# A change to a kernel

A Trainium2 kernel in raw Bass. Each change is traced through the code before it is run; then its result is given, and at the end why.

## The inputs

From the reference program:

~~~python
kernel_name = 'mk_macaron_d2_jaxref_r8_d2c130'
~~~

The reference program's inputs, by name, type and shape:

~~~text
L0_attn_x: float32 [8, 512, 128]
L0_attn_W_in: float32 [400, 128]
L0_attn_conv_w: float32 [384, 4]
L0_attn_conv_b: float32 [384]
L0_attn_A_param: float32 [16]
L0_attn_dt_bias: float32 [16]
L0_attn_W_out: float32 [128, 128]
L0_ffn_w_gate: float32 [8, 128]
L0_ffn_W1: float32 [8, 128, 512]
L0_ffn_b1: float32 [8, 512]
L0_ffn_W2: float32 [8, 512, 128]
L0_ffn_b2: float32 [8, 128]
L1_attn_W_q: float32 [128, 128]
L1_attn_W_k: float32 [128, 128]
L1_attn_W_v: float32 [128, 128]
L1_ffn_wqkv: float32 [2, 128, 1536]
L1_ffn_q_scale: float32 [2, 64]
L1_ffn_k_scale: float32 [2, 64]
L1_ffn_wo: float32 [2, 512, 128]
L1_ffn_ln_g: float32 [2, 128]
L1_ffn_ln_b: float32 [2, 128]
L1_ffn_w1: float32 [2, 128, 682]
L1_ffn_b1: float32 [2, 682]
L1_ffn_w2: float32 [2, 341, 128]
L1_ffn_b2: float32 [2, 128]
~~~

## The kernel

This version passes the check below. Parts that the changes do not touch are left out, as marked.

~~~python
import math
from contextlib import ExitStack
import numpy as np
import concourse.bass as bass
from concourse import mybir
F32 = mybir.dt.float32
F32R = mybir.dt.float32r
BF16 = mybir.dt.bfloat16
ALU = mybir.AluOpType
ACT = mybir.ActivationFunctionType
AX = mybir.AxisListType
P = 128
NB = 8
T = 512
TT = T // P
NE = 8
HC = 4
NH = 16
NS = 8
CHUNK = 64
WIN = 64
NW = T // WIN
HP = 4
NHD = 8
DH = 64
HID = 341
MC = 3
MW = 114
LN_EPS = 1e-5
MASKED = -1e30
TOP = 2
HALVES = 2
NH_SEQ = NB // HALVES
CAP = NH_SEQ * T
# ... lines 35 to 48 stand in the diff
    pe.matmul(out, wh, xh, start=start, stop=False)
    pe.matmul(out, wl, xh, start=False, stop=False)
    return pe.matmul(out, wh, xl, start=False, stop=stop)
START = 1
class Phase(ExitStack):
    def __init__(self, nc):
        super().__init__()
        self.nc, self.sems, self.from_zero = nc, [], []
        self.callback(self.clear)
    def sem(self, name):
        self.sems.append(self.nc.alloc_semaphore(name=name))
        return self.sems[-1]
    def zero_sem(self, name):
        self.from_zero.append(self.nc.alloc_semaphore(name=name))
        return self.from_zero[-1]
    def block(self):
        engines = (self.nc.tensor, self.nc.scalar, self.nc.vector, self.nc.gpsimd)
        for i, s in enumerate(self.sems):
            engines[i % len(engines)].sem_inc(s, START)
        self.nc.all_engine_barrier()
        return self.enter_context(self.nc.Block())
    def clear(self):
        if self.sems:
            self.nc.clear_and_free_semaphores(self.sems + self.from_zero)
            self.nc.all_engine_barrier()
class Mem:
    pass
def seq(t, b):
    return t[:, bass.ds(b * T, T)]
def split_weights(dve, pairs, sem, count):
    for raw, hi, lo in pairs:
        dve.tensor_copy(hi, raw).then_inc(sem, 1)
        count += 1
        dve.wait_ge(sem, count)
        dve.tensor_tensor(lo, raw, hi, ALU.subtract).then_inc(sem, 1)
        count += 1
    return count
def load_phase(nc, m, w, x_in, consts, x_sorted):
    with Phase(nc) as c:
        PART = 2
        raw1 = c.enter_context(nc.sbuf_tensor("raw_w1", [P, NE, T], F32))
        raw2 = c.enter_context(nc.sbuf_tensor("raw_w2", [P, NE, HC, P], F32))
        raw_low = c.enter_context(nc.sbuf_tensor("raw_low", [P, P], F32))
        low_in, blanked, spare_out = c.sem("low_in"), c.sem("blanked"), c.sem("spare_out")
        parts = [slice(e, e + PART) for e in range(0, NE, PART)]
        w1_in = [c.sem(f"w1_in{i}") for i in range(len(parts))]
        w2_in = [c.sem(f"w2_in{i}") for i in range(len(parts))]
        rest_in, steps = c.sem("moe_rest_in"), c.sem("moe_split_steps")
        xin = c.enter_context(nc.sbuf_tensor("x_tokens", [P, NB * TT, P], F32))
        consts_in = c.sem("consts_in")
        x_tokens_in = c.sem("x_tokens_in")
        turned = c.sem("x_turned")
        stored = c.sem("x_stored")
        made = c.sem("load_made")
        block = c.enter_context(nc.Block())
        @block.sync
        def _(sp):
            sp.dma_start(m.ident[:], consts["ident"]).then_inc(consts_in, 16)
            sp.dma_start(xin[:], x_in.rearrange("b (t p) d -> p (b t) d", p=P)).then_inc(x_tokens_in, 16)
            sp.dma_start(m.center[:], consts["center"]).then_inc(consts_in, 16)
            sp.dma_start(w.gate[:], consts["gate_t"]).then_inc(rest_in, 16)
            sp.dma_start(m.before[:], consts["before"]).then_inc(rest_in, 16)
            sp.dma_start(m.base0[:], consts["base0"]).then_inc(rest_in, 16)
            sp.dma_start(m.steps[:], consts["steps"]).then_inc(rest_in, 16)
            sp.dma_start(raw_low[:], consts["low"]).then_inc(low_in, 16)
            sp.dma_start(w.b2[:], consts["b2_flat"].to_broadcast([P, NE * P])).then_inc(rest_in, 16)
            sp.dma_start(w.b1[:], consts["b1_flat"].to_broadcast([P, NE * T])).then_inc(rest_in, 16)
            sp.wait_ge(blanked, 2)
            for h in range(HALVES):
                lo = h * HSTRIDE + NE * REGION
                sp.dma_start(x_sorted[lo:lo + REGION, :].rearrange("(s p) d -> p s d", p=P),
                             m.blank[:].unsqueeze(1).to_broadcast([P, REGION // P, P])).then_inc(spare_out, 16)
# ... lines 121 to 145 left out
        def _(pe):
            pe.wait_ge(consts_in, 32)
            pe.wait_ge(x_tokens_in, 16)
            for b in range(NB):
                if b >= 2:
                    pe.wait_ge(stored, b - 1)
                for t in range(TT):
                    tr = pe.transpose(m.ps[:, b % 2, t * P:(t + 1) * P], xin[:, b * TT + t, :], m.ident[:])
                tr.then_inc(turned, 1)
# ... lines 155 to 159 left out
def store_phase(nc, m, out):
    with Phase(nc) as c:
# ... lines 162 to 168 left out
        def _(pe):
            for b in range(NB):
                if b >= 2:
                    pe.wait_ge(ready, b - 1)
                for t in range(TT):
                    col = b * T + t * P
                    tr = pe.transpose(m.ps[:, b % 2, t * P:(t + 1) * P], m.x[:, col:col + P], m.ident[:])
                tr.then_inc(turned, 1)
# ... lines 177 to 188 left out
class Norm:
    def __init__(self, nc, c, m, name, cb, vb, shift=False, switch=False):
        self.m, self.cb, self.vb, self.shift, self.switch = m, cb, vb, shift, switch
        sb = lambda n: c.enter_context(nc.sbuf_tensor(f"{name}_{n}", [P, T], F32))
        self.xs, self.sq, self.rstd, self.out = sb("xs"), sb("sq"), sb("rstd"), sb("xn")
        sem = lambda n: c.sem(f"{name}_{n}")
# ... lines 195 to 197 left out
    def start(self, eng):
        if self.shift:
            eng.memset(self.xs[P // 2:, 0:1], 0.0).then_inc(self.zeroed, 1)
            eng.wait_ge(self.zeroed, START + 1)
    def take(self, eng, n, src, b, after=None):
        eng.wait_ge(self.centred, START + n)
        if self.shift:
            eng.tensor_copy(self.xs[:P // 2, :], src[:P // 2, bass.ds(b * T, T)]).then_inc(self.taken, 1)
            eng.tensor_copy(self.xs[P // 2:, 1:], src[P // 2:, bass.ds(b * T, T - 1)]).then_inc(self.taken, 1)
        else:
            eng.tensor_copy(self.xs[:], seq(src, b)).then_inc(self.taken, 1)
    def centre(self, pe, n, src=None):
# ... lines 210 to 212 left out
        pe.matmul(self.m.ps[:, self.cb, :], self.m.center[:], self.xs[:] if src is None else src, start=True,
# ... lines 214 to 234 left out
def held(nc, engine, table, lo, n, top):
    return nc.values_load_multi_w_load_instructions(
        table[0:1, bass.ds(lo, n)], engines=(engine,), min_val=0, max_val=top,
        skip_runtime_bounds_check_because="the table is made of counts that the shapes bound")[1]
def dispatch_phase(nc, m, app, w, route, x_sorted, y_sorted):
    WAYS = 2
    LB, XB, PB = 4, [5, 6], 7
    with Phase(nc) as c:
        name = f"moe{app}d"
        sb = lambda n, s, d=F32: c.enter_context(nc.sbuf_tensor(f"{name}_{n}", s, d))
        sem = lambda n: c.sem(f"{name}_{n}")
# ... lines 246 to 255 left out
        past, spent = sb("past", [P, HTILE + AFTER, NE]), sb("spent", [P, HTILE + AFTER, NE])
        owner, skipped, row = sb("owner", [P, HTILE + AFTER]), sb("skipped", [P, HTILE + AFTER]), sb("row", [P, HTILE + AFTER])
# ... lines 258 to 263 left out
        def _(pe):
            def tokens(n):
# ... lines 266 to 273 left out
                for t in range(TT):
                    tr = pe.transpose(m.ps[:, XB[n % 2], t * P:(t + 1) * P], xn[:, n % 2, t * P:(t + 1) * P], m.ident[:])
                tr.then_inc(xt_turned, 1)
# ... lines 277 to 297 left out
        def _(act):
            act.preload_act_table_set(EXP_LN)
            for b in range(NB + 2):
                if b < NB:
                    lns[b % WAYS].square(act, b // WAYS)
                if 1 <= b <= NB:
                    lns[(b - 1) % WAYS].scale(act, (b - 1) // WAYS)
                if b >= 2:
                    n = b - 2
                    act.wait_ge(peeled, START + n + 1)
                    act.activation(gate[:], gate[:], ACT.Exp).then_inc(exped, 1)
                    act.wait_ge(xt_turned, START + n + 1)
                    act.activation(route.xt[:, n, :, :].rearrange("q t d -> q (t d)"), m.ps[:, XB[n % 2], :],
                                   ACT.Copy).then_inc(xt_kept, 1)
        @block.vector
        def _(dve):
            count = [0]
            def step(ins_, wait=True):
                ins_.then_inc(chain, 1)
                count[0] += 1
                if wait:
                    dve.wait_ge(chain, START + count[0])
            def gates(n):
                l3 = m.ps[:, LB, :TT * NE].rearrange("p (t e) -> p t e", e=NE)
                dve.wait_ge(logits_done, START + n + 1)
                step(dve.tensor_reduce(peak[:], l3, AX.X, ALU.max))
                dve.tensor_tensor(gate[:], l3, peak[:].unsqueeze(2).to_broadcast([P, TT, NE]),
                                  ALU.subtract).then_inc(peeled, 1)
            def select(n):
                a = gate[:].unsqueeze(2).to_broadcast([P, TT, NE, NE])
                z = gate[:].unsqueeze(3).to_broadcast([P, TT, NE, NE])
                dve.wait_ge(exped, START + n + 1)
                step(dve.tensor_reduce(total[:], gate[:], AX.X, ALU.add), False)
                step(dve.tensor_tensor(more[:], a, z, ALU.is_gt), False)
                step(dve.tensor_tensor(ties[:], a, z, ALU.is_ge))
                step(dve.reciprocal(rtotal[:], total[:]), False)
                step(dve.tensor_tensor(ties[:], ties[:], m.before[:].unsqueeze(1).to_broadcast([P, TT, NE, NE]), ALU.mult))
                step(dve.tensor_tensor(more[:], more[:], ties[:], ALU.max))
                step(dve.tensor_reduce(rank[:], more[:], AX.X, ALU.add))
                dve.wait_ge(ranked, START + n)
                dve.tensor_scalar(chosen[:], rank[:], float(TOP), None, ALU.is_lt).then_inc(selected, 1)
                for k in range(TOP):
                    step(dve.tensor_scalar(picked[:, k, :, :], rank[:], float(k), None, ALU.is_equal), k == TOP - 1)
                step(dve.tensor_tensor(got[:], picked[:], gate[:].unsqueeze(1).to_broadcast([P, TOP, TT, NE]), ALU.mult))
                step(dve.tensor_reduce(gsum[:], got[:], AX.X, ALU.add))
                step(dve.scalar_tensor_tensor(out=route.share[:, n, :, :], in0=gsum[:], scalar=0.5,
                                              in1=rtotal[:].unsqueeze(1).to_broadcast([P, TOP, TT]), op0=ALU.mult, op1=ALU.mult))
            def positions(n):
                p3 = m.ps[:, PB, :TT * NE].rearrange("p (t e) -> p t e", e=NE)
                dve.wait_ge(ranked, START + n + 1)
                step(dve.tensor_tensor(pos[:], p3, base[:].unsqueeze(1).to_broadcast([P, TT, NE]), ALU.add))
                dve.tensor_tensor(base[:], m.ps[:, PB, TT * NE:(TT + 1) * NE], base[:], ALU.add).then_inc(placed, 1)
                step(dve.tensor_tensor(got[:], picked[:], pos[:].unsqueeze(1).to_broadcast([P, TOP, TT, NE]), ALU.mult))
                step(dve.tensor_reduce(place[:], got[:], AX.X, ALU.add))
                dve.tensor_copy(route.index[:, n, :, :], place[:]).then_inc(indexed, 1)
                dve.wait_ge(placed, START + n + 1)
            def table(h):
                one, size = slice(0, 1), HTILE + (AFTER if h == HALVES - 1 else 0)
                tile_no = m.steps[one, CAP // P:CAP // P + size]
                dve.tensor_copy(tails[:, h, :], base[one]).then_inc(tailed, 1)
                step(dve.tensor_tensor(filled[one], base[one], m.base0[one, h, :], ALU.subtract))
                step(dve.tensor_tensor(over[one], filled[one].unsqueeze(2).to_broadcast([1, NE, CAP // P]),
                                       m.steps[one, :CAP // P].unsqueeze(1).to_broadcast([1, NE, CAP // P]), ALU.is_gt))
                step(dve.tensor_reduce(tiles[one], over[one], AX.X, ALU.add))
                step(dve.tensor_tensor(prior[one], m.before[one], tiles[one].unsqueeze(1).to_broadcast([1, NE, NE]), ALU.mult))
                step(dve.tensor_reduce(ends[one], prior[one], AX.X, ALU.add))
                step(dve.tensor_tensor(ends[one], ends[one], tiles[one], ALU.add))
                step(dve.tensor_tensor(past[one, :size], ends[one].unsqueeze(1).to_broadcast([1, size, NE]),
                                       tile_no.unsqueeze(2).to_broadcast([1, size, NE]), ALU.is_le))
                step(dve.tensor_reduce(owner[one, :size], past[one, :size], AX.X, ALU.add), False)
                step(dve.tensor_tensor(spent[one, :size], past[one, :size], tiles[one].unsqueeze(1).to_broadcast([1, size, NE]), ALU.mult))
                step(dve.tensor_reduce(skipped[one, :size], spent[one, :size], AX.X, ALU.add))
                step(dve.tensor_tensor(row[one, :size], tile_no, skipped[one, :size], ALU.subtract))
                step(dve.tensor_scalar(row[one, :size], row[one, :size], float(P), float(h * HSTRIDE), ALU.mult, ALU.add))
                step(dve.scalar_tensor_tensor(out=row[one, :size], in0=owner[one, :size], scalar=float(REGION),
                                              in1=row[one, :size], op0=ALU.mult, op1=ALU.add))
                lo = h * HTILE + GROUP
                step(dve.tensor_copy(route.rows[:, lo:lo + size], row[one, :size]), False)
                step(dve.tensor_scalar(owner[one, :size], owner[one, :size], float(NE - 1), None, ALU.min))
                step(dve.tensor_copy(route.owner[:, lo:lo + size], owner[one, :size]))
            step(dve.memset(route.owner[:, :GROUP], 0), False)
            step(dve.memset(route.rows[:, :GROUP], 0), False)
            step(dve.tensor_copy(base[:], m.base0[:, 0, :]))
            for b in range(NB + 3):
                if 1 <= b <= NB:
                    if b - 1 >= 2:
                        dve.wait_ge(xt_turned, START + b - 2)
                    lns[(b - 1) % WAYS].norm(dve, (b - 1) // WAYS, xn[:, (b - 1) % 2, :])
                if 2 <= b <= NB + 1:
                    gates(b - 2)
                if b >= 3:
                    positions(b - 3)
                    if (b - 3) % NH_SEQ == NH_SEQ - 1:
                        h = (b - 3) // NH_SEQ
                        table(h)
                        if h + 1 < HALVES:
                            step(dve.tensor_copy(base[:], m.base0[:, h + 1, :]))
                if 2 <= b <= NB + 1:
                    select(b - 2)
        @block.gpsimd
        def _(pool):
            for n in range(NH_SEQ):
                pool.wait_ge(xt_kept, START + n + 1)
                pool.wait_ge(indexed, START + n + 1)
                for t in range(TT):
                    for k in range(TOP):
                        pool.indirect_dma_start(
                            x_sorted[:, :], bass.IndirectOffsetOnAxis(ap=route.index[:, n, k, t:t + 1], axis=0),
                            route.xt[:, n, t, :], None).then_inc(scattered, 16)
                    if t % BURST == BURST - 1:
                        pool.wait_ge(scattered, 16 * TOP * (TT * n + t + 1))
        if app == 0:
            @block.sync
            def _(sp):
                wide = y_sorted.rearrange("(p f c r) d -> f p c (r d)", p=P, f=FILL, r=WIDE)
                for f in range(FILL):
                    sp.dma_start(wide[f], m.x[:, NB * T:NB * T + WIDE * P].unsqueeze(1).to_broadcast([P, ROWS // P // FILL // WIDE, WIDE * P])).then_inc(m.y_blank, 16)
                for h in range(HALVES):
                    sp.wait_ge(tailed, START + h + 1)
                    at = held(nc, mybir.EngineType.SP, tails[:, h, :], 0, NE, ROWS - P)
                    for e in range(NE):
                        sp.dma_start(x_sorted[bass.ds(at[e], P), :], m.blank[:]).then_inc(blank_out, 16)
# ... lines 420 to 460 stand in the diff
                pe.wait_ge(gl_done, START + ROUND * i + q - 1)
                for k in range(HC):
                    tr = pe.transpose(m.ps[:, GB[q % 2], k * P:(k + 1) * P], g[:, q % 2, k, :], m.ident[:])
                tr.then_inc(g_turned, 1)
            def down(i, q, e):
                pe.wait_ge(gl_done, START + ROUND * i + q + 1)
                pe.wait_ge(y_done, START + ROUND * i + q - 1)
                bank = m.ps[:, YB[q % 2], :]
                flat = w.w2[:].rearrange("p e k s d -> p (e k s d)")
                for k in range(HC):
                    at = lambda n: flat[:, bass.ds(e * (HC * 2 * P) + k * 2 * P, n)]
                    pe.matmul(bank[:, :2 * P], gh[:, q % 2, k, :], at(2 * P), start=k == 0, stop=False)
                    mm = pe.matmul(bank[:, :P], gl[:, q % 2, k, :], at(P), start=False, stop=k == HC - 1)
                mm.then_inc(down_done, 1)
            def round_of(i, first=False):
# ... lines 476 to 485 stand in the diff
                        down(i, q - 3, es[q - 3 + GROUP])
            turn_x(0, 0)
            round_of(0, first=True)
            with pe.Fori(0, NR - 1) as b:
                round_of(b + 1)
            es = held(nc, mybir.EngineType.PE, route.owner, NTILE, GROUP, NE - 1)
            turn_g(NR - 1, ROUND - 2)
            down(NR - 1, ROUND - 3, es[GROUP - 3])
            turn_g(NR - 1, ROUND - 1)
            down(NR - 1, ROUND - 2, es[GROUP - 2])
            down(NR - 1, ROUND - 1, es[GROUP - 1])
# ... lines 497 to 503 stand in the diff
                act.wait_ge(g_turned, START + ROUND * i + q - 1)
                act.activation(g[:, q % 2, :, :].rearrange("p k d -> p (k d)"), pre[:, q % 2, :], ACT.Gelu).then_inc(gelued, 1)
            def upper(i, q):
                act.wait_ge(g_turned, START + ROUND * i + q + 1)
                act.wait_ge(down_done, START + ROUND * i + q - 1)
                act.activation(gh[:, q % 2, :, :].rearrange("p k d -> p (k d)"), m.ps[:, GB[q % 2], :],
# ... lines 510 to 519 stand in the diff
            act.preload_act_table_set(GELU)
            keep_x(0, 0)
            round_of(0, first=True)
            with act.Fori(0, NR - 1) as b:
                round_of(b + 1)
            upper(NR - 1, ROUND - 2)
            upper(NR - 1, ROUND - 1)
# ... lines 527 to 533 stand in the diff
                dve.wait_ge(up_done, START + ROUND * i + q + 1)
                dve.wait_ge(gelued, START + ROUND * i + q - 1)
                dve.tensor_tensor(pre[:, q % 2, :], m.ps[:, UB[q % 2], :], w.b1[:, bass.ds(e * T, T)], ALU.add).then_inc(biased, 1)
            def lower(i, q):
                dve.wait_ge(gh_done, START + ROUND * i + q + 1)
                dve.tensor_tensor(gl[:, q % 2, :, :].rearrange("p k d -> p (k d)"), m.ps[:, GB[q % 2], :],
# ... lines 540 to 559 stand in the diff
            round_of(0, first=True)
            with dve.Fori(0, NR - 1) as b:
                round_of(b + 1)
            es = held(nc, mybir.EngineType.DVE, route.owner, NTILE, GROUP, NE - 1)
            keep_y(NR - 1, ROUND - 4, es[0])
            lower(NR - 1, ROUND - 2)
            keep_y(NR - 1, ROUND - 3, es[1])
            lower(NR - 1, ROUND - 1)
            keep_y(NR - 1, ROUND - 2, es[2])
            keep_y(NR - 1, ROUND - 1, es[3])
        @block.gpsimd
        def _(pool):
            for n in range(NH_SEQ, NB):
                for t in range(TT):
                    for k in range(TOP):
                        pool.indirect_dma_start(
                            x_sorted[:, :], bass.IndirectOffsetOnAxis(ap=route.index[:, n, k, t:t + 1], axis=0),
# ... lines 577 to 584 stand in the diff
                        pool.indirect_dma_start(
                            route.yg[:, n, k, t, :], None, y_sorted[:, :],
                            bass.IndirectOffsetOnAxis(ap=route.index[:, n, k, t:t + 1], axis=0)).then_inc(gathered, 16)
                    if t % BURST == BURST - 1:
                        pool.wait_ge(gathered, 16 * TOP * (TT * n + t + 1))
        @block.sync
        def _(sp):
# ... lines 592 to 625 stand in the diff
        sb = lambda n, s: c.enter_context(nc.sbuf_tensor(f"{name}_{n}", s, F32))
        sem = lambda n: c.sem(f"{name}_{n}")
        acc = sb("acc", [P, 2, TT, P])
        first_done, summed, turned, x_done = sem("first_done"), sem("summed"), sem("turned"), sem("x_done")
        y_in = [c.zero_sem(f"{name}_y_in{n}") for n in range(NH_SEQ, NB)]
        block = c.block()
        @block.gpsimd
        def _(pool):
            for n in range(NH_SEQ, NB):
                for t in range(TT):
                    for k in range(TOP):
                        pool.indirect_dma_start(
                            route.yg[:, n, k, t, :], None, y_sorted[:, :],
                            bass.IndirectOffsetOnAxis(ap=route.index[:, n, k, t:t + 1], axis=0)).then_inc(y_in[n - NH_SEQ], 16)
        @block.vector
        def _(dve):
            def add(n):
                dve.wait_ge(turned, START + n + 1)
                xb = m.x[:, n * T:(n + 1) * T]
                dve.tensor_tensor(xb, m.ps[:, n % 2, :], xb, ALU.add).then_inc(x_done, 1)
            for n in range(NB):
                if n >= NH_SEQ:
                    dve.wait_ge(y_in[n - NH_SEQ], 16 * TOP * TT)
                if n >= 2:
                    dve.wait_ge(turned, START + n - 1)
                for t in range(TT):
                    dve.tensor_scalar(acc[:, n % 2, t, :], route.yg[:, n, 0, t, :], route.share[:, n, 0, t:t + 1], None,
                                      ALU.mult).then_inc(first_done, 1)
                for t in range(TT):
                    dve.wait_ge(first_done, START + TT * n + t + 1)
                    dve.scalar_tensor_tensor(out=acc[:, n % 2, t, :], in0=route.yg[:, n, 1, t, :],
                                             scalar=route.share[:, n, 1, t:t + 1], in1=acc[:, n % 2, t, :], op0=ALU.mult,
                                             op1=ALU.add).then_inc(summed, 1)
                if n >= 1:
                    add(n - 1)
            add(NB - 1)
        @block.tensor
        def _(pe):
            for n in range(NB):
                pe.wait_ge(summed, START + TT * (n + 1))
                if n >= 2:
                    pe.wait_ge(x_done, START + n - 1)
                for t in range(TT):
                    tr = pe.transpose(m.ps[:, n % 2, t * P:(t + 1) * P], acc[:, n % 2, t, :], m.ident[:])
                tr.then_inc(turned, 1)
def moe_route(nc, c):
    route = Mem()
    sb = lambda n, s, d=F32: c.enter_context(nc.sbuf_tensor(f"route_{n}", s, d))
    route.index, route.share = sb("index", [P, NB, TOP, TT], mybir.dt.uint32), sb("share", [P, NB, TOP, TT])
    route.owner, route.rows = sb("owner", [1, NTAB + GROUP], mybir.dt.int32), sb("rows", [1, NTAB + GROUP], mybir.dt.int32)
    route.yg = sb("yg", [P, NB, TOP, TT, P])
    route.xt = route.yg[:, NH_SEQ:, :, :, :].rearrange("q n k t d -> q (n k t d)").rearrange("q (n t d) -> q n t d", n=NB, t=TT)
    return route
def moe_weights(nc, c):
    w = Mem()
    sb = lambda n, s, d=F32: c.enter_context(nc.sbuf_tensor(n, s, d))
    w.w1h, w.w1l = sb("w1h", [P, NE, T], F32R), sb("w1l", [P, NE, T], F32R)
    w.w2 = sb("w2", [P, NE, HC, 2, P], F32R)
    w.b1, w.gate = sb("b1", [P, NE * T]), sb("w_gate", [P, NE])
    w.b2 = sb("b2", [P, NE * P])
    return w
def ssm_phase(nc, m, ins, route):
    with Phase(nc) as c:
        sb = lambda n, s, d=F32: c.enter_context(nc.sbuf_tensor(f"ssm_{n}", s, d))
        sem = lambda n: c.sem(f"ssm_{n}")
        ln = Norm(nc, c, m, "ssm_ln", 0, 1)
        DTB, ZB = 2, 3
        CONV = 4
        XB = [4, 5]
        XSTART, XRATE = 4, 2
        w_in = sb("w_in", [P, 3 * P])
        w_dt, w_dtx = sb("w_dt", [P, 2 * P - NH]), sb("w_dtx", [P, P])
# ... lines 698 to 715 left out
        xrep, cg_done, y_done, d1_done = sem("xrep"), sem("cg_done"), sem("y_done"), sem("d1_done")
# ... lines 717 to 737 left out
        def _(pe):
            def heads_x(p):
                if p >= 2:
                    pe.wait_ge(d1_done, START + p - 1)
                pe.matmul(m.ps[:, XB[p % 2], :], spread_p[:, p, :], cbx[:, 2, :], start=True, stop=True).then_inc(xrep, 1)
            def heads_y(p):
                pe.wait_ge(cg_done, START + p + 1)
                pe.matmul(m.ps[:, 7, :], gather_p[:, p, :], cg[:, p % 2, :], start=(p == 0),
                          stop=(p == NS - 1)).then_inc(y_done, 1)
# ... lines 747 to 811 left out
        def _(dve):
            count = [0]
            def step(ins_):
                ins_.then_inc(chain, 1)
                count[0] += 1
                dve.wait_ge(chain, START + count[0])
# ... lines 818 to 836 left out
            def head_states(p):
                s = p % 2
                dve.wait_ge(xrep, START + p + 1)
                dve.tensor_tensor(d1[:, s, :], m.ps[:, XB[s], :], be[:], ALU.mult).then_inc(d1_done, 1)
                dve.wait_ge(d1_done, START + p + 1)
                step(dve.tensor_tensor_scan(g[:, s, :], carry[:, 1, :], d1[:, s, :], 0.0, ALU.mult, ALU.add))
                if p >= 2:
                    dve.wait_ge(y_done, START + p - 1)
# ... lines 845 to 876 left out
            dve.wait_ge(y_done, START + NS)
# ... lines 878 to 915 left out
def gated_weights(nc, c, m):
    ws = []
    sb = lambda n, s, d=F32: c.enter_context(nc.sbuf_tensor(n, s, d))
    m.ident_bf, m.masks = sb("ident_bf", [P, P], BF16), sb("masks_bf", [P, 2, T], BF16)
    m.tiny, m.unscale = sb("tiny", [P, 1]), sb("unscale", [P, 2])
    for l in range(2):
# ... lines 922 to 926 left out
        w.bias, w.b2 = sb(f"w1_bias{l}", [P, 2 * MC]), sb(f"b2_{l}", [P, 1])
# ... lines 928 to 930 left out
def last_combine_phase(nc, m, route, y_sorted, ws, ins):
    WAYS, WB = 2, 7
    with Phase(nc) as c:
        sb = lambda n, s, d=F32: c.enter_context(nc.sbuf_tensor(f"last_{n}", s, d))
        sem = lambda n: c.sem(f"last_{n}")
# ... lines 936 to 948 left out
        def _(sp):
# ... lines 950 to 952 left out
            for l, w in enumerate(ws):
# ... lines 954 to 956 left out
                sp.dma_start(w.b2[:], ins["b2_gated"][l]).then_inc(rest2_in, 16)
            sp.wait_ge(rest2_in, START + 32)
        @block.gpsimd
        def _(pool):
            for n in range(NH_SEQ, NB):
                for t in range(TT):
                    for k in range(TOP):
                        pool.indirect_dma_start(
                            route.yg[:, n, k, t, :], None, y_sorted[:, :],
                            bass.IndirectOffsetOnAxis(ap=route.index[:, n, k, t:t + 1], axis=0)).then_inc(y_in[n - NH_SEQ], 16)
                pool.wait_ge(y_in[n - NH_SEQ], 16 * TOP * TT)
        @block.vector
        def _(dve):
# ... lines 970 to 1006 left out
            dve.tensor_copy(m.ident_bf[:], m.ident[:])
# ... lines 1008 to 1021 left out
        def _(pe):
            def bias(l):
# ... lines 1024 to 1026 left out
                for i in range(2 * MC):
                    lo = (i // MC) * HID + (i % MC) * MW
                    n = min(MW, HID - (i % MC) * MW)
                    at = l * 2 * MC + i
                    mm = pe.matmul(m.ps[:n, WB, at:at + 1], raw1s[:, l, lo:lo + n], lnw[:, l, 1:2], start=True, stop=True)
                mm.then_inc(biased, 1)
            for n in range(NB + 2):
                if n < NB:
# ... lines 1035 to 1037 left out
                    for t in range(TT):
                        tr = pe.transpose(m.ps[:, n % 2, t * P:(t + 1) * P], acc[:, n % 2, t, :], m.ident[:])
                    tr.then_inc(turned, 1)
# ... lines 1041 to 1063 left out
def macaron_phase(nc, m, app, ws, route):
    A, K, S, O, V, F, G = 0, 1, 2, 4, 5, 6, 7
    NT = T // P
# ... lines 1067 to 1073 left out
    with Phase(nc) as c:
        name = f"mac{app}"
        sb = lambda n, s, d=F32: c.enter_context(nc.sbuf_tensor(f"{name}_{n}", s, d))
        sem = lambda n: c.sem(f"{name}_{n}")
# ... lines 1078 to 1093 left out
        taken, hi_done, split = sem("taken"), sem("hi_done"), sem("split")
# ... lines 1095 to 1102 left out
        pv_done, ot_kept, y_done, u_done, v_kept = sem("pv_done"), sem("ot_kept"), sem("y_done"), sem("u_done"), sem("v_kept")
# ... lines 1104 to 1113 left out
        def _(pe):
            def project(k, j, t, lay, which):
# ... lines 1116 to 1120 left out
                if which == 2:
# ... lines 1122 to 1124 left out
                    mm3(pe, m.ps[:, V, :], x, (w.h[:, 2, :], w.l[:, 2, :])).then_inc(v_projected, 1)
                    return
                if which == 1 and t % 2 == 0:
                    pe.wait_ge(split, START + 2 * j + t // 2 + 1)
# ... lines 1129 to 1132 left out
                mm3(pe, m.ps[:, A + which, :], x, (w.h[:, which, :], w.l[:, which, :])).then_inc(qk_projected, 1)
            def turn_qk(k, t):
# ... lines 1135 to 1139 left out
                for which, kept, done in ((1, kt_kept, k_turned), (0, qt_kept, q_turned)):
                    if not live(k + 1):
                        pe.wait_ge(kept, START + k)
                    for p in range(HP):
                        tr = pe.transpose(m.ps[:, A + which, p * P:(p + 1) * P], qkn[:, t % 2, which, p * P:(p + 1) * P], m.ident[:])
                    tr.then_inc(done, 1)
            def sims(n, t):
# ... lines 1147 to 1156 left out
                for p in range(HP):
                    for k in range(2):
                        for r in range(H2):
                            rows = slice(DH * r, DH * r + DH)
                            lo = t * P + k * WIN
                            mm = pe.matmul(m.ps[k * WIN:(k + 1) * WIN, S + r, p * P:(p + 1) * P],
                                           qt[rows, p, k * WIN:(k + 1) * WIN], kt[rows, p, lo:lo + 2 * WIN],
                                           start=False, stop=True, skip_group_check=True)
                mm.then_inc(sim_done, 1)
            def turn_probs(n, r):
# ... lines 1167 to 1169 left out
                for p in range(HP):
                    tr = pe.transpose(m.ps[:, S + r, p * P:(p + 1) * P], probs[:, r, p, :], m.ident[:])
                tr.then_inc(pt_done[r], 1)
# ... lines 1173 to 1187 left out
            def output(k, j, lay):
# ... lines 1189 to 1194 left out
                mm.then_inc(y_done, 1)
# ... lines 1196 to 1208 left out
            def up(j, lay, part, i, bank, sem_, count):
# ... lines 1210 to 1215 left out
                mm3(pe, m.ps[:width[i], bank, :], (w.w1h[:, cols], w.w1l[:, cols]), (fh[:], fl[:])).then_inc(up_done, 1)
# ... lines 1217 to 1226 left out
            def item(i, lay=None):
                for t in range(NT):
                    n = i * NT + t
                    before = (i, t - 1) if t else (i - 1, NT - 1)
                    ahead = (i + (t + 3) // NT, (t + 3) % NT)
# ... lines 1232 to 1238 left out
                    project(n + 3, *ahead, lay, 1)
# ... lines 1240 to 1243 left out
                    project(n + 3, *ahead, lay, 0)
                    if t == 2:
                        down(i - 2, lay)
                    project(n + 3, *ahead, lay, 2)
# ... lines 1248 to 1269 left out
        def _(act):
# ... lines 1271 to 1284 left out
            def keep_v(k, j, t):
# ... lines 1286 to 1288 left out
                if live(k - NT):
                    act.wait_ge(pv_done, PV_BASE + k - NT + 1)
                    last, at = (j, t - 3) if t == 3 else (j - 1, t + 1)
                    act.wait_ge(v_copied[at], START + V_MOVES[at] * (last + 1))
# ... lines 1293 to 1338 left out
            def item(i, lay=None):
                for t in range(NT):
                    n = i * NT + t
                    ahead = (i + (t + 3) // NT, (t + 3) % NT)
# ... lines 1343 to 1353 left out
                    keep_v(n + 3, *ahead)
# ... lines 1355 to 1373 left out
        def _(dve):
# ... lines 1375 to 1418 left out
            def keep_out(k):
# ... lines 1420 to 1422 left out
                dve.wait_ge(y_done, START + k)
                dve.tensor_copy(ot[:].rearrange("q p k -> q (p k)"), m.ps[:, O, :]).then_inc(ot_kept, 1)
            def add_out(k, j, t, lay):
                if not live(k):
                    return
                cols = bass.ds(start_of(j, lay) + t * P, P)
                dve.wait_ge(y_done, START + k + 1)
# ... lines 1430 to 1452 left out
            def f_add(j, lay):
# ... lines 1454 to 1456 left out
                cols = bass.ds(start_of(j, lay), T)
                dve.wait_ge(down_done, START + j + 1)
                dve.scalar_tensor_tensor(out=m.u[:, cols], in0=m.ps[:, G, :], scalar=ws[l].b2[:, 0:1], in1=m.u[:, cols],
# ... lines 1460 to 1464 left out
            def item(i, lay=None):
                for t in range(NT):
                    n = i * NT + t
                    before = (i, t - 1) if t else (i - 1, NT - 1)
                    ahead = (i + (t + 3) // NT, (t + 3) % NT)
# ... lines 1470 to 1486 left out
                    rotate(n + 3, *ahead, lay)
# ... lines 1488 to 1502 left out
        def _(pool):
            def shifted(dst, sem_, j, lay):
                cols = start_of(j, lay)
                pool.tensor_copy(dst[:P // 2, :], m.u[:P // 2, bass.ds(cols, T)]).then_inc(sem_, 1)
                pool.tensor_copy(dst[P // 2:, 1:], m.u[P // 2:, bass.ds(cols, T - 1)]).then_inc(sem_, 1)
            def take(j, lay):
                if not there(j):
                    return
                pool.wait_ge(split, START + 2 * j)
# ... lines 1512 to 1526 left out
            def lower(j, s):
# ... lines 1528 to 1531 left out
                pool.tensor_tensor(hl[:, cols], hs[:, cols], hh[:, cols], ALU.subtract).then_inc(split, 1)
# ... lines 1533 to 1632 left out
def global_phase(nc, m, ins):
    with Phase(nc) as c:
        sb = lambda n, s, d=F32: c.enter_context(nc.sbuf_tensor(f"glob_{n}", s, d))
        sem = lambda n: c.sem(f"glob_{n}")
# ... lines 1637 to 1639 left out
        xh, xl = sb("xh", [P, T], F32R), sb("xl", [P, T], F32R)
# ... lines 1641 to 1643 left out
        w_in, steps, hi_done, split, projected = sem("w_in"), sem("steps"), sem("hi_done"), sem("split"), sem("projected")
# ... lines 1645 to 1658 left out
        def _(pe):
# ... lines 1660 to 1662 left out
            with pe.Fori(0, NB) as b:
                ln.variance(pe, b + 1)
                pe.wait_ge(split, START + b + 1)
                for k in (1, 0, 2):
# ... lines 1667 to 1672 left out
                    mm3(pe, m.ps[:, Q + k, :], (wh[:, k, :], wl[:, k, :]), (xh[:], xl[:])).then_inc(projected, 1)
# ... lines 1674 to 1704 left out
        def _(dve):
            def halves(n):
                dve.wait_ge(projected, START + 3 * n)
                dve.wait_ge(ln.normed, START + n + 1)
                dve.tensor_copy(xh[:], ln.out[:]).then_inc(hi_done, 1)
                dve.wait_ge(hi_done, START + n + 1)
                dve.tensor_tensor(xl[:], ln.out[:], xh[:], ALU.subtract).then_inc(split, 1)
# ... lines 1712 to 1716 left out
            with dve.Fori(0, NB) as b:
                dve.wait_ge(split, START + b + 1)
# ... lines 1719 to 1736 left out
def constants():
    k = {"ident": IDENT, "center": IDENT - np.float32(1.0 / P)}
    e = np.arange(NE)
    base0 = np.arange(HALVES)[:, None] * HSTRIDE + e[None, :] * REGION
    k["base0"] = np.tile(base0.astype(np.float32), (P, 1, 1))
    k["steps"] = np.tile(np.concatenate([np.arange(CAP // P) * P, np.arange(HTILE + AFTER)]).astype(np.float32), (P, 1))
    k["low"] = np.triu(np.ones((P, P), np.float32), 1)
    k["before"] = np.tile((e[None, :] < e[:, None]).astype(np.float32), (P, 1, 1))
    r = np.arange(P)
    sp = np.zeros((P, NS, P), np.float32)
# ... lines 1747 to 1761 left out
    first = np.where(seen & (key >= WIN), 0.0, MASKED)
    rows = [np.concatenate([w0, later]) for w0 in (first, later)]
    k["masks"] = np.tile(np.stack(rows, 1), (1, 1, HP)).astype(np.float32)
# ... lines 1765 to 1779 left out
def build(nc, ins, out):
    with ExitStack() as c:
        m = Mem()
        sb = lambda n, s, d=F32: c.enter_context(nc.sbuf_tensor(n, s, d))
        m.x = sb("x", [P, (NB + 2) * T])
        m.ident, m.center, m.mean_of = sb("ident", [P, P]), sb("center", [P, P]), sb("mean_of", [P, P])
        m.eps, m.before = sb("eps", [P, 1]), sb("before", [P, NE, NE])
        m.ps = c.enter_context(nc.psum_tensor("banks", [P, 8, T], F32))
        m.base0, m.steps = sb("base0", [P, HALVES, NE]), sb("steps", [P, CAP // P + HTILE + AFTER])
        m.low_bf, m.ones_bf = sb("low_bf", [P, P], BF16), sb("ones_bf", [P, P], BF16)
        m.blank = sb("blank", [P, P])
        x_sorted = nc.dram_tensor("x_sorted", [ROWS, P], F32)
        y_sorted = nc.dram_tensor("y_sorted", [ROWS, P], F32)
        route = moe_route(nc, c)
        with ExitStack() as moe:
            w = moe_weights(nc, moe)
            with Phase(nc) as fill:
                m.y_blank = fill.sem("y_blank")
                load_phase(nc, m, w, ins["L0_attn_x"], ins, x_sorted.ap())
                dispatch_phase(nc, m, 0, w, route, x_sorted.ap(), y_sorted.ap())
                experts_phase(nc, m, 0, w, route, x_sorted.ap(), y_sorted.ap())
                combine_phase(nc, m, 0, route, y_sorted.ap())
            ssm_phase(nc, m, ins, route)
            dispatch_phase(nc, m, 1, w, route, x_sorted.ap(), y_sorted.ap())
            experts_phase(nc, m, 1, w, route, x_sorted.ap(), y_sorted.ap())
        with ExitStack() as gated:
            m.u = gated.enter_context(nc.sbuf_tensor("u", [P, (NB + 2) * T], F32))
            ws = gated_weights(nc, gated, m)
            last_combine_phase(nc, m, route, y_sorted.ap(), ws, ins)
# ... lines 1809 to 1843 left out
USED = ["L0_attn_x", "L0_ffn_W1", "L0_ffn_W2", "gate_t", "b1_flat", "b2_flat", "before", "base0", "steps", "low", "ident", "center",
# ... lines 1845 to 1859 left out
~~~

## The check

Each version is built for the chip and then run in the instruction-level simulator with its race detector on. The run must end, and the outputs must be finite and agree with the reference within bounds. A version can fail by a data race, a semaphore race, a deadlock, NaN or inf, wrong values, a read of memory that it has not written, or a refusal by the build. The simulator fills memory that was never written with NaN and refuses most reads of bytes that still belong to an earlier tile.

## Change 1, to the kernel above

~~~diff
--- before.py
+++ after.py
@@ -35,14 +35,15 @@
 GROUP = 4
 HTILE = 40
 NTILE = HALVES * HTILE
-AFTER = 2 * GROUP
+RING = 4
+AFTER = RING * GROUP
 NTAB = NTILE + AFTER
 REGION = CAP + P
 HSTRIDE = (NE + 1) * REGION
 ROWS = HALVES * HSTRIDE
 FILL = 3
 WIDE = 6
-BURST = 2
+BURST = 4
 SS_SCALE = 65536.0
 def mm3(pe, out, w, x, start=True, stop=True):
     (wh, wl), (xh, xl) = w, x
@@ -420,41 +421,41 @@
                 sp.wait_ge(blank_out, START + 16 * NE * HALVES)
 def experts_phase(nc, m, app, w, route, x_sorted, y_sorted):
     XB, UB, GB, YB = 0, [1, 2], [3, 4], [5, 6]
-    ROUND = 2 * GROUP
+    ROUND = RING * GROUP
     NR = NTILE // ROUND
     with Phase(nc) as c:
         name = f"moe{app}e"
         sb = lambda n, s, d=F32: c.enter_context(nc.sbuf_tensor(f"{name}_{n}", s, d))
         sem = lambda n: c.sem(f"{name}_{n}")
-        xs = sb("xs", [P, 2, GROUP, P])
+        xs = sb("xs", [P, RING, GROUP, P])
         xh, xl = sb("xh", [P, 2, GROUP, P], F32R), sb("xl", [P, 2, GROUP, P], F32R)
         pre, g = sb("pre", [P, 2, T]), sb("g", [P, 2, HC, P])
         gh, gl = sb("gh", [P, 2, HC, P], F32R), sb("gl", [P, 2, HC, P], F32R)
-        y = sb("y", [P, GROUP, P])
+        y = sb("y", [P, ROUND, P])
         x_turned, xh_done, split, up_done, biased = (sem(n) for n in ("x_turned", "xh_done", "split", "up_done", "biased"))
         y_copied = sem("y_copied")
         scattered, gathered = c.zero_sem(f"{name}_scattered"), c.zero_sem(f"{name}_gathered")
         gelued, g_turned, gh_done, gl_done, down_done, y_done = (
             sem(n) for n in ("gelued", "g_turned", "gh_done", "gl_done", "down_done", "y_done"))
-        x_in = [sem(f"x_in{i}") for i in range(2)]
-        y_out = [sem(f"y_out{i}") for i in range(GROUP)]
+        x_in = [sem(f"x_in{i}") for i in range(RING)]
+        y_out = [sem(f"y_out{i}") for i in range(ROUND)]
         block = c.block()
         @block.tensor
         def _(pe):
             def turn_x(i, k):
-                pe.wait_ge(x_in[k % 2], START + 16 * GROUP * (i + k // 2 + 1))
-                pe.wait_ge(split, START + 2 * i + k)
+                pe.wait_ge(x_in[k % RING], START + 16 * GROUP * (i + k // RING + 1))
+                pe.wait_ge(split, START + RING * i + k)
                 for t in range(GROUP):
-                    tr = pe.transpose(m.ps[:, XB, t * P:(t + 1) * P], xs[:, k % 2, t, :], m.ident[:])
+                    tr = pe.transpose(m.ps[:, XB, t * P:(t + 1) * P], xs[:, k % RING, t, :], m.ident[:])
                 tr.then_inc(x_turned, 1)
             def up(i, q, e):
                 if q % GROUP == 0:
-                    pe.wait_ge(split, START + 2 * i + q // GROUP + 1)
+                    pe.wait_ge(split, START + RING * i + q // GROUP + 1)
                 pe.wait_ge(biased, START + ROUND * i + q - 1)
                 cols = bass.ds(e * T, T)
                 flat = lambda t: t[:].rearrange("p e t -> p (e t)")[:, cols]
                 k, t = q // GROUP, q % GROUP
-                mm3(pe, m.ps[:, UB[q % 2], :], (xh[:, k, t, :], xl[:, k, t, :]),
+                mm3(pe, m.ps[:, UB[q % 2], :], (xh[:, k % 2, t, :], xl[:, k % 2, t, :]),
                     (flat(w.w1h), flat(w.w1l))).then_inc(up_done, 1)
             def turn_g(i, q):
                 pe.wait_ge(gelued, START + ROUND * i + q + 1)
@@ -476,10 +477,8 @@
                 es = held(nc, mybir.EngineType.PE, route.owner, ROUND * i, ROUND + GROUP, NE - 1)
                 for q in range(ROUND):
                     up(i, q, es[q + GROUP])
-                    if q == 1:
-                        turn_x(i, 1)
-                    if q == GROUP + 1:
-                        turn_x(i, 2)
+                    if q % GROUP == 1:
+                        turn_x(i, q // GROUP + 1)
                     if q >= 2 or not first:
                         turn_g(i, q - 2)
                     if q >= 3 or not first:
@@ -497,7 +496,7 @@
         @block.scalar
         def _(act):
             def keep_x(i, k):
-                act.wait_ge(x_turned, START + 2 * i + k + 1)
+                act.wait_ge(x_turned, START + RING * i + k + 1)
                 act.activation(xh[:, k % 2, :, :].rearrange("p t d -> p (t d)"), m.ps[:, XB, :], ACT.Copy).then_inc(xh_done, 1)
             def gelu(i, q):
                 act.wait_ge(biased, START + ROUND * i + q + 1)
@@ -510,10 +509,8 @@
                                ACT.Copy).then_inc(gh_done, 1)
             def round_of(i, first=False):
                 for q in range(ROUND):
-                    if q == 1:
-                        keep_x(i, 1)
-                    if q == GROUP + 1:
-                        keep_x(i, 2)
+                    if q % GROUP == 1:
+                        keep_x(i, q // GROUP + 1)
                     if q >= 2 or not first:
                         upper(i, q - 2)
                     gelu(i, q)
@@ -527,7 +524,7 @@
         @block.vector
         def _(dve):
             def keep_x(i, k):
-                dve.wait_ge(xh_done, START + 2 * i + k + 1)
+                dve.wait_ge(xh_done, START + RING * i + k + 1)
                 dve.tensor_tensor(xl[:, k % 2, :, :].rearrange("p t d -> p (t d)"), m.ps[:, XB, :],
                                   xh[:, k % 2, :, :].rearrange("p t d -> p (t d)"), ALU.subtract).then_inc(split, 1)
             def bias(i, q, e):
@@ -540,20 +537,18 @@
                                   gh[:, q % 2, :, :].rearrange("p k d -> p (k d)"), ALU.subtract).then_inc(gl_done, 1)
             def keep_y(i, q, e):
                 dve.wait_ge(down_done, START + ROUND * i + q + 1)
-                dve.wait_ge(y_out[q % GROUP], START + 16 * (2 * i + q // GROUP))
-                dve.tensor_tensor(y[:, q % GROUP, :], m.ps[:, YB[q % 2], :P], w.b2[:, bass.ds(e * P, P)], ALU.add).then_inc(y_copied, 1)
+                dve.wait_ge(y_out[q % ROUND], START + 16 * (i + q // ROUND))
+                dve.tensor_tensor(y[:, q % ROUND, :], m.ps[:, YB[q % 2], :P], w.b2[:, bass.ds(e * P, P)], ALU.add).then_inc(y_copied, 1)
                 dve.wait_ge(y_copied, START + ROUND * i + q + 1)
-                dve.tensor_tensor(y[:, q % GROUP, :], m.ps[:, YB[q % 2], P:2 * P], y[:, q % GROUP, :], ALU.add).then_inc(y_done, 1)
+                dve.tensor_tensor(y[:, q % ROUND, :], m.ps[:, YB[q % 2], P:2 * P], y[:, q % ROUND, :], ALU.add).then_inc(y_done, 1)
             def round_of(i, first=False):
                 es = held(nc, mybir.EngineType.DVE, route.owner, ROUND * i, ROUND + GROUP, NE - 1)
                 for q in range(ROUND):
                     if q >= 4 or not first:
                         keep_y(i, q - 4, es[q])
                     bias(i, q, es[q + GROUP])
-                    if q == 1:
-                        keep_x(i, 1)
-                    if q == GROUP + 1:
-                        keep_x(i, 2)
+                    if q % GROUP == 1:
+                        keep_x(i, q // GROUP + 1)
                     if q >= 2 or not first:
                         lower(i, q - 2)
             keep_x(0, 0)
@@ -577,8 +572,8 @@
                             route.xt[:, n, t, :], None).then_inc(scattered, 16)
                     if t % BURST == BURST - 1:
                         pool.wait_ge(scattered, 16 * TOP * (TT * (n - NH_SEQ) + t + 1))
-            for i in range(GROUP):
-                pool.wait_ge(y_out[i], START + 16 * HTILE // GROUP)
+            for i in range(ROUND):
+                pool.wait_ge(y_out[i], START + 16 * len(range(i, HTILE, ROUND)))
             for n in range(NH_SEQ):
                 for t in range(TT):
                     for k in range(TOP):
@@ -592,34 +587,32 @@
             def load(n, at):
                 if n == HTILE // GROUP:
                     sp.wait_ge(scattered, 16 * TOP * TT * (NB - NH_SEQ))
-                if n >= 2:
-                    sp.wait_ge(x_turned, START + n - 1)
+                if n >= RING:
+                    sp.wait_ge(x_turned, START + n - RING + 1)
                 for t in range(GROUP):
-                    sp.dma_start(xs[:, n % 2, t, :], x_sorted[bass.ds(at[t], P), :]).then_inc(x_in[n % 2], 16)
+                    sp.dma_start(xs[:, n % RING, t, :], x_sorted[bass.ds(at[t], P), :]).then_inc(x_in[n % RING], 16)
             def store(n, at):
                 sp.wait_ge(y_done, START + n + 1)
-                sp.dma_start(y_sorted[bass.ds(at, P), :], y[:, n % GROUP, :]).then_inc(y_out[n % GROUP], 16)
-            def rows_of(n, size):
-                return held(nc, mybir.EngineType.SP, route.rows, GROUP * (n + 1), GROUP * size, ROWS - P)
-            first = rows_of(0, 2)
-            load(0, first[:GROUP])
-            load(1, first[GROUP:])
+                sp.dma_start(y_sorted[bass.ds(at, P), :], y[:, n % ROUND, :]).then_inc(y_out[n % ROUND], 16)
+            def rows_of(n):
+                return held(nc, mybir.EngineType.SP, route.rows, GROUP * (n + 1), GROUP, ROWS - P)
+            for n in range(RING):
+                load(n, rows_of(n))
             if app == 0:
                 sp.wait_ge(m.y_blank, 16 * FILL)
             for n in range(NTILE // GROUP):
-                at = rows_of(n - 1, 1) if n else None
-                ahead = rows_of(n + 2, 1)
-                load(n + 2, ahead)
+                at = rows_of(n - 1) if n else None
+                load(n + RING, rows_of(n + RING))
                 if n:
                     for t in range(GROUP):
                         store((n - 1) * GROUP + t, at[t])
-            at = rows_of(NTILE // GROUP - 1, 1)
+            at = rows_of(NTILE // GROUP - 1)
             for t in range(GROUP):
                 store(NTILE - GROUP + t, at[t])
-            for i in range(GROUP):
-                sp.wait_ge(y_out[i], START + 16 * NTILE // GROUP)
-            for k in range(2):
-                sp.wait_ge(x_in[k], START + 16 * GROUP * (NTILE // GROUP // 2 + 1))
+            for i in range(ROUND):
+                sp.wait_ge(y_out[i], START + 16 * (NTILE // ROUND))
+            for k in range(RING):
+                sp.wait_ge(x_in[k], START + 16 * GROUP * (NTILE // ROUND + 1))
 def combine_phase(nc, m, app, route, y_sorted):
     with Phase(nc) as c:
         name = f"moe{app}c"
~~~

### Trace

1. The diff in order.
- Constants: `RING = 4`, `AFTER` 8 -> 16, `NTAB` 88 -> 96, `BURST` 2 -> 4. `AFTER` sizes `past`, `spent`, `owner`, `skipped`, `row`, `m.steps` and `route.owner`/`route.rows`.
- `experts_phase`: `ROUND` 8 -> 16, `NR` 10 -> 5; `xs` gets 4 slots, `y` 16 slots, `x_in` 4 semaphores, `y_out` 16.
- PE: `turn_x`, `up` and the places of `turn_x`; bank 0, `xh`/`xl` with `k % 2`.
- ACT and DVE: `keep_x` counts, `keep_y` slots, `y_out` waits.
- Pool: the half-0 `y_out` waits and the bursts.
- SP: `load`, `store`, `rows_of`, prologue, loop and final waits.

2. Space in the experts phase, bytes per partition.
- `m` tensors: 20480+1536+4+256+64+288+512+512 = 23652.
- `route`: 256+256+400+400+32768 = 34080.
- Weights: 32768+32768+16384+32+4096 = 86048.
- Phase: `xs` 8192, `xh`/`xl` 8192, `pre` 4096, `g` 4096, `gh`/`gl` 8192, `y` 8192 = 40960.
- The total is 184740, against about 212992 usable on the Trainium skill's SBUF page. It fits. The load phase adds 49664 to 143780, giving 193444, and fits too. Twelve more `y_out` and two more `x_in` semaphores are a small growth.

3. Are the `x_in` counts right? Group g = RING*i+k. `turn_x(0,0)` waits 64 on slot 0. `turn_x(0,4)` waits START+128 on slot 0, where groups 0 and 4 land. `turn_x(4,4)` is group 20 and waits START+64*6; slot 0 gets groups 0,4,...,20, six loads. A refill waits `x_turned >= START + n - RING + 1`: load 4 waits START+1, the turn of group 0. Increments for the next fill therefore cannot reach a pending wait. The last wait, 64*(5+1), matches groups 0 to 23, six per slot.

4. Does the two-slot `xh`/`xl` still hold? `keep_x` for group k follows `turn_x(i, k)`, issued after up q = 4(k-1)+1. The last up of group k-2 precedes it on PE, and the Trainium skill's TensorE page says MATMULs complete in program order. ROUND/GROUP is 4, even, so k=4 and the next round's k=0 share parity 0. `split >= START + RING*i + k` frees bank 0 before its rewrite. Closed.

5. `y` slots. In round i, `keep_y(i, -4)` has slot 12 and waits START+16*(i-1); the tile is 16i-4, with i-1 earlier uses of slot 12. For q=5, i=2 the wait is START+32, tiles 5 and 21. Final waits of 16*5 match 80/16. Pool's half wait: slots 0 to 7 have i, i+16, i+32 below 40, so 48; slots 8 to 15 have two, so 32. The third store of a slot is issued only after `keep_y` has waited for the second, so a full count means the right stores landed.

6. Deadlock? SP iteration n loads n+4, which waits for `x_turned` of group n, then stores group n-1. PE turns group n at q=1 of group n-1, after down of tile about 4n-6. `keep_y` there needs stores 16 tiles back, issued iterations earlier. Load 10 waits for all second-half scatters; pool issues them before its `y_out` waits and waits only on its own `scattered` in the printed lines. SP's four prologue loads need no turn. No cycle is seen.

7. Bursts. With BURST=4 the wait comes at t=3: 16*2*(4n+4), exactly the DMAs issued. Eight indirect DMAs are outstanding instead of four; scatter destinations are distinct rows and the gathers read stored rows. `combine_phase` leaves 32 per n unwaited, so the larger burst has a parallel. The counts close.

8. Table shapes. `table(1)`: size = 40+16 = 56, lo = 44, end = 100, and `route.rows` has 96+4 = 100. `m.steps` has 16+56 columns, and `constants()` builds that many. PE's `held(... ROUND * i, 20 ...)` at i=4 reads 64..83. SP at n=19 calls `rows_of(23)`, entries 96..99, all written. The loads of 20 values need more registers than 12; the builder's limit is not printed.

9. What values stand in entries 96..99? They are tile numbers 52..55 of half 1. For a tile beyond the used ones, `past` is 1 for all eight experts, so owner = 8 and skipped = total tiles S. Then row = (tile - S)*128 + HSTRIDE + 8*REGION. REGION = 2048+128 = 2176, 17 tiles. HSTRIDE = 19584, ROWS = 39168. So row = 36992 + 128*(tile - S), and ROWS-P = 39040 permits tile - S <= 16.

10. How large is S? A half assigns 4*512*2 = 4096 rows to eight experts, S = sum of ceil(count/128). The least is 32, the most floor((4096+8*127)/128) = 39. Old table: last tile 47, 47-32 = 15 <= 16, always inside. New table: last tile 55, which needs S >= 39. That demands nearly every expert's last tile to be almost empty. For ordinary counts S is near 36: tile 53 gives 17, row 39168 = ROWS, wholly past `x_sorted`; tile 55 gives 19, row 39424.

11. Is that row really used? `load(n + RING, rows_of(n + RING))` at n=19 issues `sp.dma_start(xs[:, n % RING, t, :], x_sorted[bass.ds(at[t], P), :])` for n=23, t=0..3. Nothing clamps `row`; only `owner` gets a min with NE-1. `held` skips the runtime check on the word of the shapes and declares `max_val` ROWS-P, which no longer holds. The data of group 23 is never turned, so values would not suffer, but the DMA itself leaves the tensor. Half 0 has size 40, and 39-32 = 7 stays inside.

12. Weighing. The ring, slot and semaphore counts all close, and space closes. The prefetch of four groups ahead runs the spare rows past the 17-tile spare region of half 1 in the first `experts_phase`, unless S is 39. The forecast is an out-of-bounds DRAM read at the end of that phase. Smaller risks are a register shortage at build from 20 held values, and the overrun being tolerated because its data is unused.

Verdict before the run: it reads memory that it has not written, or goes out of bounds (chance of passing: 8 in 100).

### Result

The version read memory that it had not written, or went out of bounds.

~~~text
OOBError: RegAP byte_offset=20054016 out of bounds for memref x_sorted with byte size max_offset=20054016
~~~

## Trying a fix

Steps 9 to 11 found it: the message's 20054016 is 39168 rows of 512 bytes, so row equals ROWS and the read of `x_sorted` starts at its end. The repair must bound `row` by ROWS - P in `table`, before `route.rows`, as `owner` already is.

~~~diff
--- before.py
+++ after.py
@@ -373,4 +373,5 @@
                 step(dve.scalar_tensor_tensor(out=row[one, :size], in0=owner[one, :size], scalar=float(REGION),
                                               in1=row[one, :size], op0=ALU.mult, op1=ALU.add))
+                step(dve.tensor_scalar(row[one, :size], row[one, :size], float(ROWS - P), None, ALU.min))
                 lo = h * HTILE + GROUP
                 step(dve.tensor_copy(route.rows[:, lo:lo + size], row[one, :size]), False)
~~~

Every stored tile has tile - S at most 7, so the bound of 39040 alters only prefetched groups, whose data is never turned. The clamped reads hit the last 128 spare rows, which `load_phase` fills from `m.blank`. The new step keeps the `chain` count through `step` and needs no space. The rest of the first experts phase and the later phases remain unseen by the failing run, but their printed counts close, so a pass is likely. Chance of passing: 88 in 100.

The patched version passed the check.

The run confirms that the bound on `row` ends the out-of-bounds read, and that both experts phases and all later phases pass with the ring of four; the patched version was not run on a chip. The patch cures the fault: `route.rows` now holds an address inside `x_sorted`. It gives up no overlap of the change. One short step more runs in `table`, for half 0 too, where the bound never bites.

## Why change 1 failed

The rule is that an access must stay inside its tensor, whether or not the data is used afterwards. Here it is also the row table's own promise: `held` declares `max_val` ROWS - P and skips the runtime check because "the table is made of counts that the shapes bound". Before the change the eight entries of `AFTER` kept that promise for any S, by one tile to spare. On a chip the harm is unclear: the read would leave the tensor, and the Trainium skill's hang page ties invalid DMA addresses to aborts, but what lies past `x_sorted` is not printed.

The trace in hindsight. The forecast was right, by the true cause. Steps 9 to 11 decided it: the row formula, the missing clamp, and a prefetch that issues the DMA.

Step 7 is false in "`combine_phase` leaves 32 per n unwaited": pool issues TT*TOP = 8 per n there, 32 over all four.

Step 10's "S is near 36" was a guess. The message fixes only tile - S = 17, which any S from 32 to 38 allows. For S of 32 to 34 that tile is 49 to 51, loaded with group 22 rather than group 23.

The second doubts, registers for 20 held values and an overrun being tolerated, are settled: the build went through and the simulator objected. The patched version keeps the 20 values.

To carry over. When a prefetch is deepened and its address table lengthened, compute the address of the last spare entry from the smallest possible work count and compare it with the tensor's end, even if the loaded data is never used.
